# Edge counting: the extra tiles of each 32-node window handled one at a time through two alternating slots, with span rows loaded one window ahead

A Trainium2 kernel in raw Bass, reviewed for correctness before it was run.

## The reference

~~~python
import numpy as np
import jax
import jax.numpy as jnp
def _softmax(x, axis=-1):
    return jax.nn.softmax(x, axis=axis)
def _gelu(x):
    return jax.nn.gelu(x, approximate=True)
def _silu(x):
    return jax.nn.silu(x)
def _sigmoid(x):
    return jax.nn.sigmoid(x)
def _layernorm(x, axis=-1, eps=1e-05):
    m = jnp.mean(x, axis=axis, keepdims=True)
    v = jnp.var(x, axis=axis, keepdims=True)
    return (x - m) / jnp.sqrt(v + eps)
def _scatter_add(tgt, idx, src, axis=0):
    return tgt.at[idx].add(src)
def _segment_sum(src, seg, n):
    return jax.ops.segment_sum(src, seg, n)
kernel_name = 'mk_gnn_resnorm_d4_gnn_r32_e3b3e5'
def setup_inputs(seed: int=0):
    np.random.seed(seed)
    _w = jnp.asarray
    def _rec_inputs():
        import jax
        import jax.numpy as jnp
        _gk = jax.random.key(seed)
        x = -0.000202 + 1 * jax.random.normal(jax.random.fold_in(_gk, 1), (3125, 64), jnp.float32)
        _s = jax.random.randint(jax.random.fold_in(_gk, 2), (50000,), 0, 3125, jnp.int32)
        _d = jax.random.randint(jax.random.fold_in(_gk, 3), (50000,), 0, 3125, jnp.int32)
        _loop = jnp.arange(3125, dtype=jnp.int32)
        src = jnp.concatenate([_s, _d, _loop])
        dst = jnp.concatenate([_d, _s, _loop])
        _o = jnp.argsort(dst, stable=True)
        src = src[_o]
        dst = dst[_o]
        edge_type_8 = jax.random.randint(jax.random.fold_in(_gk, 14), (103125,), 0, 8, jnp.int32)
        node_vec1 = jax.random.uniform(jax.random.fold_in(_gk, 15), (3125, 1), jnp.float32, 0.0, 0.999993)
        return (x, src, dst, edge_type_8, node_vec1)
    x, src, dst, edge_type_8, node_vec1 = _rec_inputs()
    def _L0_gnn_setup():
        import jax, jax.numpy as jnp
        import numpy as np
        EPS = 1e-05
        def _bn(x):
            mu = jnp.mean(x, axis=0, keepdims=True)
            var = jnp.var(x, axis=0, keepdims=True)
            return (x - mu) * jax.lax.rsqrt(var + EPS)
        def _conv(x, src, tgt, norm, W):
            n = x.shape[0]
            agg = x + jax.ops.segment_sum(x[src], tgt, num_segments=n)
            return norm * agg @ W
        def _biconv(x, src, tgt, norm, norm_t, W_out, W_back):
            return _conv(x, src, tgt, norm, W_out) + _conv(x, tgt, src, norm_t, W_back)
        key = jax.random.key(seed)
        ks = jax.random.split(key, 9)
        N, E, C = (3125, 1250000, 64)
        x = jax.random.normal(ks[0], (N, C), dtype=jnp.float32)
        sources = jax.random.randint(ks[1], (E,), 0, N)
        targets = jax.random.randint(ks[2], (E,), 0, N)
        norm = jax.random.uniform(ks[3], (N, 1), dtype=jnp.float32)
        norm_t = jax.random.uniform(ks[4], (N, 1), dtype=jnp.float32)
        std = float(np.sqrt(2.0 / (C + C)))
        W1_out = jax.random.normal(ks[5], (C, C), dtype=jnp.float32) * std
        W1_back = jax.random.normal(ks[6], (C, C), dtype=jnp.float32) * std
        W2_out = jax.random.normal(ks[7], (C, C), dtype=jnp.float32) * std
        W2_back = jax.random.normal(ks[8], (C, C), dtype=jnp.float32) * std
        return {'x': x, 'sources': sources, 'targets': targets, 'norm': norm, 'norm_t': norm_t, 'W1_out': W1_out, 'W1_back': W1_back, 'W2_out': W2_out, 'W2_back': W2_back}
    _L0_gnn_all = _L0_gnn_setup()
    _L0_gnn_in = {k: v for k, v in _L0_gnn_all.items() if k in ('W1_out', 'W1_back', 'W2_out', 'W2_back')}
    del _L0_gnn_all
    def _L1_gnn_setup():
        import jax, jax.numpy as jnp
        import numpy as np
        N_NODES = 50000
        N_EDGES = 25000
        D_IN = 64
        D_HID = 128
        D_OUT = 64
        key = jax.random.key(seed)
        k0, k1, k2, k3 = jax.random.split(key, 4)
        x = jax.random.normal(k0, (N_NODES, D_IN), dtype=jnp.float32)
        edge_index = jax.random.randint(k1, (2, N_EDGES), 0, N_NODES, dtype=jnp.int32)
        W1 = jax.random.normal(k2, (2 * D_IN, D_HID), dtype=jnp.float32) * 0.05
        b1 = jnp.zeros((D_HID,), dtype=jnp.float32)
        W2 = jax.random.normal(k3, (D_HID, D_OUT), dtype=jnp.float32) * 0.05
        b2 = jnp.zeros((D_OUT,), dtype=jnp.float32)
        return {'x': x, 'edge_index': edge_index, 'W1': W1, 'b1': b1, 'W2': W2, 'b2': b2}
    _L1_gnn_all = _L1_gnn_setup()
    _L1_gnn_in = {k: v for k, v in _L1_gnn_all.items() if k in ('W1', 'b1', 'W2', 'b2')}
    del _L1_gnn_all
    def _L2_gnn_setup():
        import jax, jax.numpy as jnp
        import numpy as np
        N, E, D, H, C = (50000, 25000, 64, 2, 64)
        def _transformer_conv(x, src, dst, wq, bq, wk, bk, wv, bv, ws, bs):
            n = x.shape[0]
            q = (x @ wq + bq).reshape(n, H, C)
            k = (x @ wk + bk).reshape(n, H, C)
            v = (x @ wv + bv).reshape(n, H, C)
            qi = q[dst]
            kj = k[src]
            vj = v[src]
            alpha = jnp.einsum('ehc,ehc->eh', qi, kj) / jnp.sqrt(jnp.asarray(C, x.dtype))
            amax = jax.ops.segment_max(alpha, dst, num_segments=n)
            amax = jnp.where(jnp.isfinite(amax), amax, 0.0)
            ex = jnp.exp(alpha - amax[dst])
            denom = jax.ops.segment_sum(ex, dst, num_segments=n)
            a = ex / (denom[dst] + 1e-16)
            out = jax.ops.segment_sum(a[:, :, None] * vj, dst, num_segments=n)
            out = out.mean(axis=1)
            return out + x @ ws + bs
        key = jax.random.key(seed)
        ks = jax.random.split(key, 20)
        x = jax.random.normal(ks[0], (N, D), dtype=jnp.float32)
        edge_index = jax.random.randint(ks[1], (2, E), 0, N, dtype=jnp.int64)
        s = 1.0 / np.sqrt(D)
        def lin(k, din, dout):
            return jax.random.uniform(k, (din, dout), jnp.float32, -s, s)
        inp = {'x': x, 'edge_index': edge_index}
        i = 2
        for l, din in ((1, D), (2, C)):
            for nm, dout in (('wq', H * C), ('wk', H * C), ('wv', H * C), ('ws', C)):
                inp[f'l{l}_{nm}'] = lin(ks[i], din, dout)
                i += 1
                inp[f"l{l}_{nm.replace('w', 'b')}"] = jnp.zeros((dout,), jnp.float32)
        return inp
    _L2_gnn_all = _L2_gnn_setup()
    _L2_gnn_in = {k: v for k, v in _L2_gnn_all.items() if k in ('l1_wq', 'l1_bq', 'l1_wk', 'l1_bk', 'l1_wv', 'l1_bv', 'l1_ws', 'l1_bs', 'l2_wq', 'l2_bq', 'l2_wk', 'l2_bk', 'l2_wv', 'l2_bv', 'l2_ws', 'l2_bs')}
    del _L2_gnn_all
    def _L3_gnn_setup():
        import jax, jax.numpy as jnp
        import numpy as np
        N_NODES = 3125
        N_EDGES = 50000
        DIM = 64
        N_REL = 8
        N_LAYERS = 2
        def _rgcn_layer(x, W, W_root, b, src, dst, edge_type, num_nodes, num_rel):
            h = jnp.einsum('nd,rdf->rnf', x, W)
            msg = h[edge_type, src]
            comb = dst * num_rel + edge_type
            cnt = jax.ops.segment_sum(jnp.ones(src.shape, dtype=x.dtype), comb, num_segments=num_nodes * num_rel)
            norm = 1.0 / jnp.clip(cnt[comb], 1.0)
            agg = jax.ops.segment_sum(msg * norm[:, None], dst, num_segments=num_nodes)
            return agg + x @ W_root + b
        key = jax.random.key(seed)
        ks = jax.random.split(key, 6)
        x = jax.random.normal(ks[0], (N_NODES, DIM), dtype=jnp.float32)
        weight = jax.random.normal(ks[1], (N_LAYERS, N_REL, DIM, DIM), dtype=jnp.float32) * (1.0 / np.sqrt(DIM))
        root = jax.random.normal(ks[2], (N_LAYERS, DIM, DIM), dtype=jnp.float32) * (1.0 / np.sqrt(DIM))
        bias = jnp.zeros((N_LAYERS, DIM), dtype=jnp.float32)
        edge_index = jax.random.randint(ks[3], (2, N_EDGES), 0, N_NODES, dtype=jnp.int32)
        edge_type = jax.random.randint(ks[4], (N_EDGES,), 0, N_REL, dtype=jnp.int32)
        return {'x': x, 'weight': weight, 'root': root, 'bias': bias, 'edge_index': edge_index, 'edge_type': edge_type}
    _L3_gnn_all = _L3_gnn_setup()
    _L3_gnn_in = {k: v for k, v in _L3_gnn_all.items() if k in ('weight', 'root', 'bias')}
    del _L3_gnn_all
    return {'x': x, 'src': src, 'dst': dst, 'edge_type_8': edge_type_8, 'node_vec1': node_vec1, 'L0_gnn_W1_out': _L0_gnn_in['W1_out'], 'L0_gnn_W1_back': _L0_gnn_in['W1_back'], 'L0_gnn_W2_out': _L0_gnn_in['W2_out'], 'L0_gnn_W2_back': _L0_gnn_in['W2_back'], 'L1_gnn_W1': _L1_gnn_in['W1'], 'L1_gnn_b1': _L1_gnn_in['b1'], 'L1_gnn_W2': _L1_gnn_in['W2'], 'L1_gnn_b2': _L1_gnn_in['b2'], 'L2_gnn_l1_wq': _L2_gnn_in['l1_wq'], 'L2_gnn_l1_bq': _L2_gnn_in['l1_bq'], 'L2_gnn_l1_wk': _L2_gnn_in['l1_wk'], 'L2_gnn_l1_bk': _L2_gnn_in['l1_bk'], 'L2_gnn_l1_wv': _L2_gnn_in['l1_wv'], 'L2_gnn_l1_bv': _L2_gnn_in['l1_bv'], 'L2_gnn_l1_ws': _L2_gnn_in['l1_ws'], 'L2_gnn_l1_bs': _L2_gnn_in['l1_bs'], 'L2_gnn_l2_wq': _L2_gnn_in['l2_wq'], 'L2_gnn_l2_bq': _L2_gnn_in['l2_bq'], 'L2_gnn_l2_wk': _L2_gnn_in['l2_wk'], 'L2_gnn_l2_bk': _L2_gnn_in['l2_bk'], 'L2_gnn_l2_wv': _L2_gnn_in['l2_wv'], 'L2_gnn_l2_bv': _L2_gnn_in['l2_bv'], 'L2_gnn_l2_ws': _L2_gnn_in['l2_ws'], 'L2_gnn_l2_bs': _L2_gnn_in['l2_bs'], 'L3_gnn_weight': _L3_gnn_in['weight'], 'L3_gnn_root': _L3_gnn_in['root'], 'L3_gnn_bias': _L3_gnn_in['bias']}
def reference(x, src, dst, edge_type_8, node_vec1, L0_gnn_W1_out, L0_gnn_W1_back, L0_gnn_W2_out, L0_gnn_W2_back, L1_gnn_W1, L1_gnn_b1, L1_gnn_W2, L1_gnn_b2, L2_gnn_l1_wq, L2_gnn_l1_bq, L2_gnn_l1_wk, L2_gnn_l1_bk, L2_gnn_l1_wv, L2_gnn_l1_bv, L2_gnn_l1_ws, L2_gnn_l1_bs, L2_gnn_l2_wq, L2_gnn_l2_bq, L2_gnn_l2_wk, L2_gnn_l2_bk, L2_gnn_l2_wv, L2_gnn_l2_bv, L2_gnn_l2_ws, L2_gnn_l2_bs, L3_gnn_weight, L3_gnn_root, L3_gnn_bias):
    import jax
    import jax.numpy as jnp
    def _L0_gnn_ref(x, sources, targets, norm, norm_t, W1_out, W1_back, W2_out, W2_back):
        import jax, jax.numpy as jnp
        import numpy as np
        EPS = 1e-05
        def _bn(x):
            mu = jnp.mean(x, axis=0, keepdims=True)
            var = jnp.var(x, axis=0, keepdims=True)
            return (x - mu) * jax.lax.rsqrt(var + EPS)
        def _conv(x, src, tgt, norm, W):
            n = x.shape[0]
            agg = x + jax.ops.segment_sum(x[src], tgt, num_segments=n)
            return norm * agg @ W
        def _biconv(x, src, tgt, norm, norm_t, W_out, W_back):
            return _conv(x, src, tgt, norm, W_out) + _conv(x, tgt, src, norm_t, W_back)
        save = x
        h = _bn(jax.nn.relu(x))
        h = _biconv(h, sources, targets, norm, norm_t, W1_out, W1_back)
        h = _bn(jax.nn.relu(h))
        h = _biconv(h, sources, targets, norm, norm_t, W2_out, W2_back)
        return save + h
    def _L1_gnn_ref(x, edge_index, W1, b1, W2, b2):
        import jax, jax.numpy as jnp
        import numpy as np
        N_NODES = 50000
        N_EDGES = 25000
        D_IN = 64
        D_HID = 128
        D_OUT = 64
        row, col = (edge_index[0], edge_index[1])
        x_row = x[row]
        x_col = x[col]
        h = jnp.concatenate([x_row, x_col - x_row], axis=1)
        h = jax.nn.relu(h @ W1 + b1)
        h = h @ W2 + b2
        out = jax.ops.segment_max(h, row, num_segments=x.shape[0])
        out = jnp.where(jnp.isfinite(out), out, jnp.zeros_like(out))
        return out
    def _L2_gnn_ref(x, edge_index, l1_wq, l1_bq, l1_wk, l1_bk, l1_wv, l1_bv, l1_ws, l1_bs, l2_wq, l2_bq, l2_wk, l2_bk, l2_wv, l2_bv, l2_ws, l2_bs):
        import jax, jax.numpy as jnp
        import numpy as np
        N, E, D, H, C = (50000, 25000, 64, 2, 64)
        def _transformer_conv(x, src, dst, wq, bq, wk, bk, wv, bv, ws, bs):
            n = x.shape[0]
            q = (x @ wq + bq).reshape(n, H, C)
            k = (x @ wk + bk).reshape(n, H, C)
            v = (x @ wv + bv).reshape(n, H, C)
            qi = q[dst]
            kj = k[src]
            vj = v[src]
            alpha = jnp.einsum('ehc,ehc->eh', qi, kj) / jnp.sqrt(jnp.asarray(C, x.dtype))
            amax = jax.ops.segment_max(alpha, dst, num_segments=n)
            amax = jnp.where(jnp.isfinite(amax), amax, 0.0)
            ex = jnp.exp(alpha - amax[dst])
            denom = jax.ops.segment_sum(ex, dst, num_segments=n)
            a = ex / (denom[dst] + 1e-16)
            out = jax.ops.segment_sum(a[:, :, None] * vj, dst, num_segments=n)
            out = out.mean(axis=1)
            return out + x @ ws + bs
        src, dst = (edge_index[0], edge_index[1])
        h = _transformer_conv(x, src, dst, l1_wq, l1_bq, l1_wk, l1_bk, l1_wv, l1_bv, l1_ws, l1_bs)
        h = _transformer_conv(h, src, dst, l2_wq, l2_bq, l2_wk, l2_bk, l2_wv, l2_bv, l2_ws, l2_bs)
        return h
    def _L3_gnn_ref(x, weight, root, bias, edge_index, edge_type):
        import jax, jax.numpy as jnp
        import numpy as np
        N_NODES = 3125
        N_EDGES = 50000
        DIM = 64
        N_REL = 8
        N_LAYERS = 2
        def _rgcn_layer(x, W, W_root, b, src, dst, edge_type, num_nodes, num_rel):
            h = jnp.einsum('nd,rdf->rnf', x, W)
            msg = h[edge_type, src]
            comb = dst * num_rel + edge_type
            cnt = jax.ops.segment_sum(jnp.ones(src.shape, dtype=x.dtype), comb, num_segments=num_nodes * num_rel)
            norm = 1.0 / jnp.clip(cnt[comb], 1.0)
            agg = jax.ops.segment_sum(msg * norm[:, None], dst, num_segments=num_nodes)
            return agg + x @ W_root + b
        src, dst = (edge_index[0], edge_index[1])
        num_nodes = x.shape[0]
        num_rel = weight.shape[1]
        for l in range(weight.shape[0]):
            x = _rgcn_layer(x, weight[l], root[l], bias[l], src, dst, edge_type, num_nodes, num_rel)
        return x
    edge_index = jnp.stack([src, dst])
    deg = jnp.maximum(jax.ops.segment_sum(jnp.ones(dst.shape, jnp.float32), dst, num_segments=3125), 1.0)
    deg_isqrt = deg ** (-0.5)
    x = _layernorm(x + _L0_gnn_ref(x, src, dst, deg_isqrt[:, None], node_vec1, L0_gnn_W1_out, L0_gnn_W1_back, L0_gnn_W2_out, L0_gnn_W2_back), axis=-1)
    x = _layernorm(x + _L1_gnn_ref(x, edge_index, L1_gnn_W1, L1_gnn_b1, L1_gnn_W2, L1_gnn_b2), axis=-1)
    x = _layernorm(x + _L2_gnn_ref(x, edge_index, L2_gnn_l1_wq, L2_gnn_l1_bq, L2_gnn_l1_wk, L2_gnn_l1_bk, L2_gnn_l1_wv, L2_gnn_l1_bv, L2_gnn_l1_ws, L2_gnn_l1_bs, L2_gnn_l2_wq, L2_gnn_l2_bq, L2_gnn_l2_wk, L2_gnn_l2_bk, L2_gnn_l2_wv, L2_gnn_l2_bv, L2_gnn_l2_ws, L2_gnn_l2_bs), axis=-1)
    x = _layernorm(x + _L3_gnn_ref(x, L3_gnn_weight, L3_gnn_root, L3_gnn_bias, edge_index, edge_type_8), axis=-1)
    return x
_drawn_inputs = setup_inputs
def setup_inputs(seed=0):
    import zlib
    import numpy as np
    out = dict(_drawn_inputs(seed))
    spreads = {'L1_gnn_b1': (0.0, 0.1),
     'L1_gnn_b2': (0.0, 0.1),
     'L2_gnn_l1_bq': (0.0, 0.8),
     'L2_gnn_l1_bk': (0.0, 0.8),
     'L2_gnn_l1_bv': (0.0, 0.1),
     'L2_gnn_l1_bs': (0.0, 0.1),
     'L2_gnn_l2_bq': (0.0, 0.8),
     'L2_gnn_l2_bk': (0.0, 0.8),
     'L2_gnn_l2_bv': (0.0, 0.1),
     'L2_gnn_l2_bs': (0.0, 0.1),
     'L3_gnn_bias': (0.0, 0.1)}
    factors = {'L2_gnn_l1_wq': 3.784, 'L2_gnn_l1_wk': 3.536, 'L2_gnn_l2_wq': 8.0, 'L2_gnn_l2_wk': 7.583}
    for name, (base, spread) in spreads.items():
        noise = np.random.default_rng([zlib.crc32(name.encode()), seed]).standard_normal(out[name].shape)
        drawn = base * np.exp(spread * noise) if base else spread * noise
        out[name] = jnp.asarray(drawn.astype(out[name].dtype))
    for name, factor in factors.items():
        out[name] = (out[name] * factor).astype(out[name].dtype)
    return out
~~~

## The kernel before

This version passed the check below.

Parts that the change does not touch are left out, as marked.

~~~python
import concourse.bass as bass
from concourse import mybir
from concourse.alu_op_type import AluOpType as ALU
from contextlib import ExitStack, contextmanager
import itertools
F32 = mybir.dt.float32
I32 = mybir.dt.int32
I16 = mybir.dt.int16
F16 = mybir.dt.float16
BF16 = mybir.dt.bfloat16
ACT = mybir.ActivationFunctionType
AX = mybir.AxisListType
ds = bass.ds
P = 128
N = 3125
E = 103125
D = 64
NREL = 8
W = -(-N // P)
NP = W * P
TAIL = N - (W - 1) * P
T = -(-E // P)
CH = -(-T // P)
NT = CH * P
FULL_T = E // P
LAST_T = E - FULL_T * P
G = 4
NO_NODE = 4000.0
CUT = 512
SLICES = [(c, min(CUT, NP - c)) for c in range(0, NP, CUT)]
BW = 3
NB = -(-W // BW)
MAXR = -(-NP // 8)
MINR = 6
NARROW = 16.0
EPS = 1e-5
NEG = -1e30
_serial = itertools.count()
class Own:
    def __init__(self, eng, sem):
        self.eng, self.sem, self.base, self.n = eng, sem, 0, 0
    def at(self, base):
# ... lines 43 to 46 left out
    def wait(self):
        self.eng.wait_ge(self.sem, self.base + self.n)
    def do(self, ins):
        self.did(ins)
        self.wait()
def wait_alone(eng, sem, value, passed):
    eng.wait_ge(sem, value)
    eng.sem_inc(passed, 1)
class Kept:
    def __init__(self, nc):
        self.nc, self.sems = nc, []
    def sem(self, name):
        self.sems.append(self.nc.alloc_semaphore(name))
# ... lines 60 to 65 left out
def allocate(nc, ctx):
    k = Kept(nc)
    def sb(name, shape, dt):
        return ctx.enter_context(nc.sbuf_tensor(name, shape, dt))
# ... lines 70 to 90 left out
    k.cnt_spans = nc.dram_tensor("count_spans", [k.cnt_windows, 4], I32).ap()
    k.table = nc.dram_tensor("window_table", [W, 4], I32).ap()
    k.rounds = nc.dram_tensor("neighbour_rounds", [W, 4], I32).ap()
    k.table_row = sb("table_row", [1, W, 4], I32)
    k.rounds_row = sb("rounds_row", [1, W, 4], I32)
    k.ways = nc.dram_tensor("neighbour_ways", [1, 4], I32).ap()
    k.at = nc.dram_tensor("count_rows", [W, P, NP], BF16).ap()
    k.a = nc.dram_tensor("count_panels", [W, P, W, P], BF16).ap()
    k.q = nc.dram_tensor("edge_q", [NP, 2 * D], F32).ap()
    k.h = nc.dram_tensor("rel_h", [NREL * NP, D], F32).ap()
    return k
def allocate_convolution(nc, ctx, k):
    sb = lambda n, s, d: ctx.enter_context(nc.sbuf_tensor(n, s, d))
# ... lines 104 to 106 left out
def allocate_edges(nc, ctx, k):
    sb = lambda n, s, d: ctx.enter_context(nc.sbuf_tensor(n, s, d))
    k.p = sb("p", [P, W, 2 * D], F32)
def allocate_attention(nc, ctx, k):
    sb = lambda n, s, d: ctx.enter_context(nc.sbuf_tensor(n, s, d))
# ... lines 112 to 114 left out
def prepare(nc, k, x, src, dst, edge_type, node_vec1):
    with ExitStack() as ctx:
        sb = lambda n, s, d: ctx.enter_context(nc.sbuf_tensor(n, s, d))
# ... lines 118 to 133 left out
        tp = [ctx.enter_context(nc.psum_tensor(f"tp{j}", [P, 2 * CUT], F32)) for j in range(3)]
        bc = ctx.enter_context(nc.psum_tensor("bc", [W, CUT], F32))
# ... lines 136 to 194 left out
        def _(v):
# ... lines 196 to 208 left out
            for r in range(NREL):
                own.did(v.tensor_scalar(k.type_hot[:, :, r], typ[:, :], float(r), None, ALU.is_equal))
            v.wait_ge(consts, 8)
            for c in range(2):
# ... lines 213 to 267 left out
def span_tables(nc, k, name, count, nodes, step, least, fixed, table, row_out):
    with ExitStack() as ctx:
        sb = lambda n, s, d: ctx.enter_context(nc.sbuf_tensor(f"{name}_{n}", s, d))
# ... lines 271 to 273 left out
        hit = sb("hit", [count, NT], F32)
        place = sb("place", [count, NT], F32)
        bound = sb("bound", [count, 4], F32)
        ni = sb("ni", [count, 1], I32)
        nf = sb("nf", [count, 1], F32)
        row = sb("row", [count, 4], I32)
        bc = [ctx.enter_context(nc.psum_tensor(f"{name}_bc{j}", [count, 2 * CUT], F32)) for j in range(2)]
        before_ps = ctx.enter_context(nc.psum_tensor(f"{name}_before", [count, CUT], F32))
# ... lines 282 to 285 left out
        def _(pool):
            pool.iota(lo[:, :], pattern=[[0, 1]], base=0, channel_multiplier=nodes,
                      allow_small_or_imprecise_dtypes=True).then_inc(consts, 1)
            pool.iota(hi[:, :], pattern=[[0, 1]], base=nodes - 1, channel_multiplier=nodes,
                      allow_small_or_imprecise_dtypes=True).then_inc(consts, 1)
            pool.iota(place[:, :], pattern=[[1, NT]], base=0, channel_multiplier=0,
                      allow_small_or_imprecise_dtypes=True).then_inc(consts, 1)
        @block.tensor
# ... lines 294 to 303 left out
        def _(v):
# ... lines 305 to 309 left out
            own.do(v.scalar_tensor_tensor(hit[:, :], bc[1][:, 0:NT], hi[:, 0:1], hit[:, :], ALU.is_le, ALU.mult))
            own.do(v.scalar_tensor_tensor(bc[0][:, 0:NT], place[:, :], 1.0, hit[:, :], ALU.add, ALU.mult))
            own.did(v.tensor_reduce(bound[:, 1:2], bc[0][:, 0:NT], AX.X, ALU.max))
            own.do(v.scalar_tensor_tensor(hit[:, :], place[:, :], -float(NT), hit[:, :], ALU.add, ALU.mult))
            own.do(v.tensor_reduce(bound[:, 0:1], hit[:, :], AX.X, ALU.min))
            own.do(v.tensor_scalar(bound[:, 0:1], bound[:, 0:1], float(NT), None, ALU.add))
# ... lines 316 to 324 left out
            own.did(v.memset(row[:, 3:4], 0))
            own.do(v.scalar_tensor_tensor(bound[:, 3:4], lo[:, :], float(fixed) / nodes, bound[:, 0:1],
                                          ALU.mult, ALU.add))
            own.do(v.tensor_scalar(bound[:, 3:4], bound[:, 3:4], -float(NT), None, ALU.add))
# ... lines 329 to 334 left out
        def _(sp):
# ... lines 336 to 339 left out
            sp.wait_ge(stored, 32)
def load_row(eng, row, bounds):
    regs = [eng.alloc_register(f"row_{next(_serial)}") for _ in bounds]
    eng.load(regs, row)
    out = []
    for reg, (lo, hi) in zip(regs, bounds):
        kept = eng.alloc_register(f"row_{next(_serial)}")
        eng.reg_alu(kept, reg, lo, ALU.max)
        out.append(eng.snap(kept, min_val=lo, max_val=hi))
    return out
def window_tiles(eng, k, w):
    return load_row(eng, k.table_row[:, ds(w, 1), 0:3].rearrange("a w c -> a (w c)"), ((0, T), (2 * G, T + 2 * G), (NT - T, NT + W * (T + 2 * G))))
def count_edges(nc, k):
    with ExitStack() as ctx:
        sb = lambda n, s, d: ctx.enter_context(nc.sbuf_tensor(f"cnt_{n}", s, d))
        sem = lambda n: k.sem(f"cnt_{n}")
        SETS = 4
        FIX = k.cnt_fixed
        WC = k.cnt_windows
        LO = NP // 4
        HALF = LO // 2
        high = sb("high", [P, NT], F32)
        iota_l = sb("iota_l", [P, LO], F16)
        iota_k = sb("iota_k", [P, P], F32)
        kbase = sb("kbase", [P, WC], F32)
        pair = sb("pair", [P, NT, 2], F32)
        here = [sb(f"here{u}", [P, P], I16) for u in range(SETS)]
        now = [sb(f"now{u}", [P, FIX, 2], F32) for u in range(SETS)]
        kind = [sb(f"kind{u}", [P, FIX, NREL], BF16) for u in range(SETS)]
        hot_k = sb("hot_k", [P, FIX, P], BF16)
        hot_l = sb("hot_l", [P, FIX, LO], BF16)
        more_k = sb("more_k", [P, SETS, 2, P], BF16)
        more_l = sb("more_l", [P, SETS, 2, LO], BF16)
        rows = [sb(f"rows{u}", [P, LO], BF16) for u in range(SETS)]
        kinds = sb("kinds", [P, WC, NREL], F32)
        fold_i = sb("fold_i", [P, P + 96], F32)
        fold = sb("fold", [P, P + 96], F32)
        ps = [ctx.enter_context(nc.psum_tensor(f"cnt_ps{u}", [P, 2 * CUT], F32)) for u in range(SETS)]
        iotas, own_v, ready, laid, hots, used, more_hots, more_used, copied, folded = map(
            sem, ("iotas", "own", "ready", "laid", "hots", "used", "more_hots", "more_used", "copied", "folded"))
        stored = [sem(f"stored{u}") for u in range(SETS)]
        passed = [sem(f"passed{e}") for e in range(3)]
        block = ctx.enter_context(nc.Block())
        out = k.at.rearrange("w (q n) (h l) -> (w q) (n h) l", q=4, h=4)
        STEPS = FIX // 2
        def spans(eng, w):
            bounds = ((0, T), (FIX + 2, T + FIX + 2), (NT - T, NT + WC * (T + FIX + 2)))
            return [load_row(eng, k.cnt_row[:, ds(w + u, 1), 0:3].rearrange("a w c -> a (w c)"), bounds)
                    for u in range(SETS)]
        @block.gpsimd
        def _(pool):
            for t, step, base, part in ((iota_l, 1, 0, 0), (iota_k, 1, 0, 0), (kbase, P, 0, 0),
                                        (fold_i, -4, 4 * 96, 1)):
                pool.iota(t[:, :], pattern=[[step, t.shape[1]]], base=base, channel_multiplier=part,
                          allow_small_or_imprecise_dtypes=True).then_inc(iotas, 1)
        @block.vector
        def _(v):
            own = Own(v, own_v)
            own.do(v.tensor_scalar(high[:, :], k.src_t[:, :], float(LO), None, ALU.is_ge))
            for n in (2, 3):
                own.do(v.scalar_tensor_tensor(high[:, :], k.src_t[:, :], float(n * LO), high[:, :],
                                              ALU.is_ge, ALU.add))
            own.did(v.scalar_tensor_tensor(pair[:, :, 0], high[:, :], -float(LO), k.src_t[:, :], ALU.mult, ALU.add))
            own.did(v.scalar_tensor_tensor(pair[:, :, 1], k.dst_t[:, :], 4.0, high[:, :], ALU.mult, ALU.add))
            v.wait_ge(iotas, 4)
            own.do(v.tensor_scalar(fold[:, :], fold_i[:, :], 0.0, None, ALU.is_ge))
            own.do(v.scalar_tensor_tensor(fold[:, :], fold_i[:, :], 3.0, fold[:, :], ALU.is_le, ALU.mult))
            v.sem_inc(ready, 1)
            v.sem_inc(more_used, NT + FIX)
            def tile(keys, lows, u, low_at, key_at):
                v.tensor_scalar(keys, here[u][:, :], key_at, None, ALU.is_equal)
                return v.tensor_scalar(lows, iota_l[:, :], low_at, None, ALU.is_equal)
            def fixed(w, u, s):
                v.wait_ge(used, w * STEPS + (u * STEPS + s + 1))
                for j in (2 * s, 2 * s + 1):
                    last = tile(hot_k[:, j, :], hot_l[:, j, :], u, now[u][:, j, 0:1], now[u][:, j, 1:2])
                last.then_inc(hots, 1)
            with v.Fori(0, WC - SETS + 1, SETS) as w:
                rows_ = spans(v, w)
                for u in range(SETS):
                    first, end, place = rows_[u]
                    v.wait_ge(laid, w + u + 1)
                    fixed(w, u, 0)
                    with v.Fori(first + FIX, end, 2) as t0:
                        v.wait_ge(more_used, t0 + place)
                        for j in range(2):
                            t = t0 + j
                            last = tile(more_k[:, u, j, :], more_l[:, u, j, :], u,
                                        pair[:, ds(t, 1), 0], pair[:, ds(t, 1), 1])
                        last.then_inc(more_hots, 2)
                    for s in range(1, STEPS):
                        fixed(w, u, s)
        @block.tensor
        def _(pe):
            pe.sem_inc(used, STEPS)
            pe.sem_inc(more_hots, NT + FIX)
            pe.wait_ge(ready, 1)
            def tile(u, keys, lows, kinds_, fresh):
                for c in range(2):
                    pe.matmul(ps[u][:, c * CUT:c * CUT + HALF], keys, lows[:, c * HALF:(c + 1) * HALF],
                              start=fresh, stop=True, skip_group_check=True)
                return pe.matmul(ps[u][:, CUT + HALF:CUT + HALF + NREL], keys, kinds_, start=False, stop=True,
                                 skip_group_check=True)
            def fixed(w, u, s):
                pe.wait_ge(hots, w * STEPS + (u * STEPS + s + 1))
                for j in (2 * s, 2 * s + 1):
                    last = tile(u, hot_k[:, j, :], hot_l[:, j, :], kind[u][:, j, :], j == 0)
                last.then_inc(used, 1)
            with pe.Fori(0, WC - SETS + 1, SETS) as w:
                rows_ = spans(pe, w)
                for u in range(SETS):
                    first, end, place = rows_[u]
                    pe.wait_ge(copied, w + u + 1)
                    fixed(w, u, 0)
                    with pe.Fori(first + FIX, end, 2) as t0:
                        pe.wait_ge(more_hots, t0 + place + 2)
                        for j in range(2):
                            last = tile(u, more_k[:, u, j, :], more_l[:, u, j, :],
                                        k.type_hot[:, ds(t0 + j, 1), :].rearrange("p a r -> p (a r)"), False)
                        last.then_inc(more_used, 2)
                    for s in range(1, STEPS):
                        fixed(w, u, s)
            pe.wait_ge(copied, WC + SETS)
            for q in range(4):
                last = pe.matmul(ps[0][:, 0:W * NREL], fold[:, 96 - 32 * q:96 - 32 * q + P],
                                 kinds[:, :, :].rearrange("p (w q) r -> p q w r", q=4)[:, q, :, :],
                                 start=(q == 0), stop=(q == 3))
            last.then_inc(folded, 1)
        @block.scalar
        def _(act):
            act.sem_inc(copied, SETS)
            for u in range(SETS):
                act.sem_inc(stored[u], 16)
            act.wait_ge(ready, 1)
            def lay(w, u, first):
                act.activation(now[u][:, :, :], pair[:, ds(first, FIX), :], ACT.Copy)
                act.activation(kind[u][:, :, :], k.type_hot[:, ds(first, FIX), :], ACT.Copy)
                act.activation(here[u][:, :], iota_k[:, :], ACT.Identity, bias=kbase[:, ds(w, 1)]).then_inc(laid, 1)
            def keep(w, u):
                act.wait_ge(used, w * STEPS + ((u + 2) * STEPS))
                act.wait_ge(stored[u], w * 4 + 16)
                act.activation(kinds[:, ds(w + u, 1), :].rearrange("p a r -> p (a r)"),
# ... lines 482 to 485 left out
            def lay_next(w, u):
                row = k.cnt_row[:, w + u:w + u + 1, 0:1] if isinstance(w, int) else k.cnt_row[:, ds(w + u, 1), 0:1]
                lay(w + u, u % SETS, load_row(act, row.rearrange("a w c -> a (w c)"), ((0, T),))[0])
            for u in range(2):
                lay_next(0, u)
            with act.Fori(0, WC - 2 * SETS + 1, SETS) as w:
                for u in range(SETS):
                    keep(w, u)
                    lay_next(w, u + 2)
            for u in range(SETS):
                keep(WC - SETS, u)
                if u < 2:
                    lay_next(WC - SETS, u + 2)
            act.wait_ge(folded, 1)
            act.activation(k.cnt8[:, :, :], ps[0][:, 0:W * NREL].rearrange("p (w r) -> p w r", r=NREL), ACT.Copy)
        @block.sync
        def _(sp):
            with sp.Fori(0, WC - SETS + 1, SETS) as w:
                for u in range(SETS):
                    sp.wait_ge(copied, w + (u + 1 + SETS))
                    sp.dma_start(out[ds(w + u, 1)].rearrange("a p l -> p (a l)"), rows[u][:, :]
                                 ).then_inc(stored[u], 16)
            for u in range(SETS):
                sp.wait_ge(stored[u], 16 + 16 * (WC // SETS))
def turn_nodes(nc, k, source, func, name):
    with ExitStack() as ctx:
        sem = lambda n: k.sem(n)
        ps = ctx.enter_context(nc.psum_tensor(f"{name}_ps", [D, 7 * CUT], F32))
# ... lines 514 to 530 left out
def conv_features(nc, k, w_out, w_back, name):
    with ExitStack() as ctx:
        sb = lambda n, s, d: ctx.enter_context(nc.sbuf_tensor(f"{name}_{n}", s, d))
# ... lines 534 to 541 left out
        ps = ctx.enter_context(nc.psum_tensor(f"{name}_ps", [P, 7 * CUT], F32))
# ... lines 543 to 594 left out
def conv_sums(nc, k, first, name):
    with ExitStack() as ctx:
        sb = lambda n, s, d: ctx.enter_context(nc.sbuf_tensor(f"{name}_{n}", s, d))
# ... lines 598 to 603 left out
        by_src = ctx.enter_context(nc.psum_tensor(f"{name}_src", [P, 4 * CUT], F32))
        by_dst = [ctx.enter_context(nc.psum_tensor(f"{name}_dst{u}", [P, CUT], F32)) for u in range(2)]
        tps = [ctx.enter_context(nc.psum_tensor(f"{name}_t{u}", [P, 2 * CUT], BF16)) for u in range(2)]
# ... lines 607 to 613 left out
        GRP = [(b, min(8, W - b)) for b in range(0, W, 8)]
        NG = len(GRP)
        def windows(eng, body):
            with eng.Fori(0, W - 1, 2) as w:
                body(w, 0)
                body(w + 1, 1)
            body(W - 1, 0)
        @block.sync
        def _(sp):
            def load(w, u):
                sp.wait_ge(summed, w + 1)
                sp.dma_start(rows[u][:, :], k.at[ds(w, 1), :, :].rearrange("w p n -> p (w n)")
                             ).then_inc(rows_in[u], 16)
                if not first:
                    sp.dma_start(panel[u][:, :, :], k.a[ds(w, 1), :, :, :].rearrange("w p k d -> p (w k) d")
                                 ).then_inc(panel_in[u], 16)
# ... lines 630 to 719 left out
def conv_result(nc, k, name):
    with ExitStack() as ctx:
        sb = lambda n, s, d: ctx.enter_context(nc.sbuf_tensor(f"{name}_{n}", s, d))
# ... lines 723 to 746 left out
def add_and_norm(nc, k, scale, name):
    with ExitStack() as ctx:
        sb = lambda n, s, d: ctx.enter_context(nc.sbuf_tensor(f"{name}_{n}", s, d))
# ... lines 750 to 776 left out
def edge_features(nc, k, w1, b1):
    with ExitStack() as ctx:
        sb = lambda n, s, d: ctx.enter_context(nc.sbuf_tensor(f"ef_{n}", s, d))
# ... lines 780 to 790 left out
        ps = [ctx.enter_context(nc.psum_tensor(f"ef_ps{u}", [P, CUT], F32)) for u in range(4)]
        pt = [ctx.enter_context(nc.psum_tensor(f"ef_pt{u}", [W, CUT], F32)) for u in range(3)]
# ... lines 793 to 796 left out
        H = 2 * D
        PAIRS = [(w, min(2, W - w)) for w in range(0, W, 2)]
# ... lines 799 to 866 left out
def edge_maxima(nc, k, w2, b2, narrow):
    with ExitStack() as ctx:
        name = "en" if narrow else "ew"
        sb = lambda n, s, d: ctx.enter_context(nc.sbuf_tensor(f"{name}_{n}", s, d))
        sem = lambda n: k.sem(f"{name}_{n}")
        H = 2 * D
        F = 4
        SLOTS = 4
        RING = 2 * MAXR
        BLOCKS = [(c, min(BW * P, NP - c)) for c in range(0, NP, BW * P)]
        THIRD = -(-NB // 3)
        CW = 16 * NB if narrow else NP
# ... lines 879 to 895 left out
        tps = [ctx.enter_context(nc.psum_tensor(f"{name}_t{u}", [P, F * P], F32)) for u in range(2)]
        ops = [ctx.enter_context(nc.psum_tensor(f"{name}_o{u}", [P, CUT], F32)) for u in range(2)]
# ... lines 898 to 905 left out
        block = ctx.enter_context(nc.Block())
        def once(eng):
            at = 0 if narrow else 1
            return eng.If(eng.value_load(k.ways[0:1, at:at + 1], min_val=0, max_val=1) > 0)
        def window_rounds(eng, w):
            return load_row(eng, k.rounds_row[:, ds(w, 1), 0:2].rearrange("a w c -> a (w c)"), ((MINR, MAXR + 1), (0, W * (MAXR + 1))))
        def all_rounds(eng):
            rounds, before = window_rounds(eng, W - 1)
            return rounds + before
        @block.sync
        def _(sp):
            with once(sp):
# ... lines 918 to 920 left out
                with sp.Fori(0, W) as w:
                    sp.wait_ge(raw_free, w + 1)
                    sp.dma_start(raw[:, ds(w % 2, 1), :].rearrange("p u (a d) -> p (u a) d", d=P),
                                 k.a[:, :, ds(w, 1), :].rearrange("a p k d -> p a (k d)")).then_inc(raw_in, 16)
                    wait_alone(sp, raw_in, w * 16 + 16, passed[3])
        @block.gpsimd
        def _(pool):
            with once(pool):
# ... lines 929 to 932 left out
                with pool.Fori(0, all_rounds(pool), 2) as g:
                    def lay(i):
                        if i % 2 == 0:
                            wait_alone(pool, found, g + i // 2 + 1, passed[0])
                        wait_alone(pool, taken, g * 2 + i + 1, passed[0])
                        o = i % 2 * F
                        pool.tensor_copy(now[i][:, :], numbers[:, ds(g // 2 % (RING // 2), 1), i // 2, o:o + F]
                                         .rearrange("p a e -> p (a e)")).then_inc(now_ok, 1)
                    lay(0)
                    for i in range(SLOTS):
                        if i + 1 < SLOTS:
                            lay(i + 1)
                        wait_alone(pool, now_ok, g * 2 + i + 1, passed[0])
                        for j in range(F):
                            pool.indirect_dma_start(
# ... lines 948 to 951 left out
        def _(v):
            with once(v):
# ... lines 954 to 960 left out
                own.did(v.tensor_scalar(has[:, :], k.uniq[:, :], 0.0, None, ALU.is_gt))
                wait_alone(v, own_v, own.base + own.n, passed[1])
                v.wait_ge(consts, 33)
                begun = own.base + own.n
                def search(w, piece):
# ... lines 966 to 969 left out
                    if part == 0:
                        cols = slice(blocks.start * BW * P, min(NP, blocks.stop * BW * P))
                        v.wait_ge(raw_in, (w + 1) * 16)
                        y.did(v.scalar_tensor_tensor(left[:, cols],
                                                     raw[:, ds(w % 2, 1), cols].rearrange("p a c -> p (a c)"), 0.0,
                                                     place[:, cols], ALU.is_gt, ALU.mult))
                        wait_alone(v, own_y, y.base + y.n, passed[1])
                        if third == 2:
                            v.sem_inc(raw_free, 1)
# ... lines 979 to 984 left out
                    for b in blocks:
# ... lines 986 to 990 left out
                        else:
                            o = (part // 2 * NB + b) * 8
                            y.did(v.max(cand[:, o:o + 8], row))
                    wait_alone(v, own_y, y.base + y.n, passed[1])
                PIECES = 12
                def take(w, g):
                    x.at(g * 6 + w)
                    x.did(v.tensor_copy(work[:, :], cand[:, :]))
                    wait_alone(v, own_x, x.base + x.n, passed[1])
                def find(w, g):
                    x.at(g * 6 + w + 1)
# ... lines 1002 to 1025 left out
                def open_(w, g):
                    own.at(g * 4 + w * 3 + begun)
                    own.did(v.memset(best[:, :], -3.0e38))
                    wait_alone(v, own_v, own.base + own.n, passed[1])
                def close(w, g):
                    own.at(g * 4 + w * 3 + (begun + 1))
                    own.do(v.tensor_tensor(best[:, :], best[:, :], b2s[:, :], ALU.add))
                    own.did(v.tensor_scalar(k.z[:, ds(w, 1), :].rearrange("p a d -> p (a d)"), best[:, :],
                                            has[:, ds(w, 1)], None, ALU.mult))
                    wait_alone(v, own_v, own.base + own.n, passed[1])
                @contextmanager
                def loop(a, b):
                    with v.If(b > a):
                        with v.Fori(a, b) as r:
                            yield r
                def window(w, before, following, after):
                    rounds, start = window_rounds(v, w)
                    if following:
# ... lines 1044 to 1147 left out
def attention_features(nc, k, wq, bq, wk, bk, wv, bv, ws, bs, name):
    with ExitStack() as ctx:
        sb = lambda n, s, d: ctx.enter_context(nc.sbuf_tensor(f"{name}_{n}", s, d))
        sem = lambda n: k.sem(f"{name}_{n}")
        H = 2 * D
        KV = H + D
        wqk = sb("wqk", [D + 1, 2, H], F32)
        wvs = sb("wvs", [D + 1, KV], F32)
        qk = [ctx.enter_context(nc.psum_tensor(f"{name}_qk{u}", [P, CUT], F32)) for u in range(4)]
        vs = [ctx.enter_context(nc.psum_tensor(f"{name}_vs{u}", [P, CUT], F32)) for u in range(4)]
# ... lines 1158 to 1161 left out
        VS = [(w, min(2, W - w)) for w in range(0, W, 2)]
# ... lines 1163 to 1200 left out
def attention(nc, k, name):
    with ExitStack() as ctx:
        sb = lambda n, s, d: ctx.enter_context(nc.sbuf_tensor(f"{name}_{n}", s, d))
        sem = lambda n: k.sem(f"{name}_{n}")
        NS = len(SLICES)
        UNIT = [(b, min(2, W - b)) for b in range(0, W, 2)]
        NU = len(UNIT)
        CHUNK = [(0, 3), (3, 7), (7, 10), (10, NU)]
        NC = len(CHUNK)
        chunk_of = [c for c, (a, b) in enumerate(CHUNK) for _ in range(a, b)]
        def slot(j):
            return j % 2 if j < CHUNK[0][1] else (j + 1) % 2
        def slot_before(j):
# ... lines 1214 to 1227 left out
        sps = [[ctx.enter_context(nc.psum_tensor(f"{name}_s{u}{h}", [P, CUT], F32)) for h in range(2)]
               for u in range(2)]
        tps = [ctx.enter_context(nc.psum_tensor(f"{name}_t{u}", [P, CUT], F32)) for u in range(2)]
        ops = [ctx.enter_context(nc.psum_tensor(f"{name}_o{u}", [P, CUT], F32)) for u in range(2)]
# ... lines 1232 to 1238 left out
        block = ctx.enter_context(nc.Block())
        def windows(eng, body):
            body(0, 0, True)
            with eng.Fori(1, W - 2, 2) as w:
# ... lines 1243 to 1277 left out
        def _(act):
# ... lines 1279 to 1295 left out
            def take_out(w, u):
                act.wait_ge(summed, (w + 1) * NU + 2)
                act.wait_ge(backed, w + 1)
                act.activation(out_t[:, :], ops[u][:, 0:P], ACT.Copy).then_inc(outed, 1)
            def window(w, u, following):
                for c, (a, b) in enumerate(CHUNK):
                    if c == 0:
# ... lines 1303 to 1317 left out
        def _(pe):
# ... lines 1319 to 1361 left out
            NEXT = {0: 2, 1: 3, 3: 4, 5: 5, 7: 6}
            def window(w, u, following):
                more = not (isinstance(w, int) and w == W - 1)
                if more:
# ... lines 1366 to 1380 left out
        def _(v):
# ... lines 1382 to 1401 left out
            TOP = 3
# ... lines 1403 to 1424 left out
            FINISH = 5
# ... lines 1426 to 1428 left out
            find_top(0, 0)
            def window(w, u, following):
                more = not (isinstance(w, int) and w == W - 1)
                def veils(*which):
# ... lines 1433 to 1450 left out
def relation_features(nc, k, weight, root, bias, name):
    with ExitStack() as ctx:
        sb = lambda n, s, d: ctx.enter_context(nc.sbuf_tensor(f"{name}_{n}", s, d))
# ... lines 1454 to 1456 left out
        ps = [ctx.enter_context(nc.psum_tensor(f"{name}_ps{u}", [P, CUT], F32)) for u in range(6)]
        rs = [ctx.enter_context(nc.psum_tensor(f"{name}_rs{u}", [P, CUT], F32)) for u in range(2)]
# ... lines 1459 to 1499 left out
def relation_sums(nc, k, name):
    with ExitStack() as ctx:
        sb = lambda n, s, d: ctx.enter_context(nc.sbuf_tensor(f"{name}_{n}", s, d))
        sem = lambda n: k.sem(f"{name}_{n}")
        SLOTS = 2 * G
# ... lines 1505 to 1512 left out
        ps = ctx.enter_context(nc.psum_tensor(f"{name}_ps", [P, 2, CUT], F32))
        gat = [sem(f"gat{j}") for j in range(SLOTS)]
        passed = [sem(f"passed{e}") for e in range(3)]
        now_ok, arrived, spread, multiplied, read, own_v = map(
            sem, ("now_ok", "arrived", "spread", "multiplied", "read", "own"))
        block = ctx.enter_context(nc.Block())
        def last_place(eng):
            _, end, place = window_tiles(eng, k, W - 1)
            return end + place
        @block.scalar
        def _(act):
            act.sem_inc(now_ok, NT)
            with act.Fori(0, W) as w:
                first, end, place = window_tiles(act, k, w)
                with act.Fori(first, end, G) as t0:
                    at = act.snap(t0 + place)
                    half = act.snap(at // G % 2)
                    for j in range(G):
                        act.wait_ge(arrived, at + j + 1)
                        act.activation(now[:, ds(half * G + j, 1)], k.msg_row[:, ds(t0 + j, 1)],
                                       ACT.Copy).then_inc(now_ok, 1)
            wait_alone(act, arrived, last_place(act) + SLOTS, passed[1])
            act.sem_inc(now_ok, SLOTS)
        @block.gpsimd
        def _(pool):
            with pool.Fori(NT, last_place(pool), SLOTS) as n:
                for j in range(SLOTS):
                    wait_alone(pool, spread, n + j + 1, passed[0])
                    wait_alone(pool, now_ok, n + j + 1, passed[0])
                    pool.indirect_dma_start(
                        out=got[:, j, :], out_offset=None, in_=k.h[:, :],
                        in_offset=bass.IndirectOffsetOnAxis(ap=now[:, j:j + 1], axis=0)).then_inc(gat[j], 16)
        @block.sync
        def _(sp):
            sp.sem_inc(arrived, NT + SLOTS)
            gathered = sp.alloc_register(f"{name}_gathered")
            sp.reg_mov(gathered, 16)
            with sp.Fori(NT, last_place(sp), SLOTS) as n:
                here_ = sp.snap(gathered, min_val=16)
                for j in range(SLOTS):
                    sp.wait_ge(gat[j], here_)
# ... lines 1554 to 1556 left out
        def _(v):
# ... lines 1558 to 1561 left out
            begun = own.n
            def tiles(t0, place):
                at = v.snap(t0 + place)
                half = v.snap(at // G % 2)
                for j in range(G):
                    if j % 2 == 0:
                        v.wait_ge(multiplied, at + j + 2)
                        v.tensor_tensor(hot[:, j:j + 2, :], here[:, :].unsqueeze(1).broadcast_to([P, 2, P]),
                                        k.dst_t[:, ds(t0 + j, 2)].unsqueeze(2).broadcast_to([P, 2, P]),
                                        ALU.is_equal)
                    v.wait_ge(arrived, at + j + 1 + SLOTS)
                    v.tensor_tensor(typed[j][:, :, :],
                                    got[:, ds(half * G + j, 1), :].broadcast_to([P, NREL, D]),
                                    k.type_hot[:, ds(t0 + j, 1), :].rearrange("p a r -> p (a r)")
                                    .unsqueeze(2).broadcast_to([P, NREL, D]), ALU.mult).then_inc(spread, 1)
            def finish(w, end_place, opened):
# ... lines 1578 to 1586 left out
                own.did(v.tensor_tensor(z, z, total[:, :], ALU.add))
                wait_alone(v, own_v, own.base + own.n, passed[2])
            def window(w, finish_before):
                first, end, place = window_tiles(v, k, w)
                if finish_before:
                    v.wait_ge(spread, first + place + SLOTS)
                own.at(w * 4 + (begun if not finish_before else begun - 3))
                own.did(v.tensor_scalar(here[:, :], k.iota_p[:, :], k.wbase[:, ds(w, 1)], None, ALU.add))
                wait_alone(v, own_v, own.base + own.n, passed[2])
                tiles(first, place)
                if finish_before:
                    finish(w - 1, first + place, 1)
                with v.Fori(first + G, end, G) as t0:
                    tiles(t0, place)
                return end + place
            window(0, False)
            with v.Fori(1, W - 1) as w:
                window(w, True)
            complete = window(W - 1, True)
            finish(W - 1, complete, 0)
        @block.tensor
        def _(pe):
            pe.sem_inc(multiplied, NT + G)
            pe.sem_inc(read, 2)
            def tiles(w, at, fresh):
                for j in range(G):
                    pe.wait_ge(spread, at + j + 1 + SLOTS)
                    pe.matmul(ps[:, ds(w % 2, 1), :].rearrange("p a c -> p (a c)"), hot[:, j, :],
                              typed[j][:, :, :].rearrange("p r d -> p (r d)"),
                              start=fresh and j == 0, stop=True, skip_group_check=True).then_inc(multiplied, 1)
            with pe.Fori(0, W) as w:
                first, end, place = window_tiles(pe, k, w)
                pe.wait_ge(read, w + 1)
                tiles(w, pe.snap(first + place), True)
                with pe.Fori(first + G, end, G) as t0:
                    tiles(w, pe.snap(t0 + place), False)
def store_nodes(nc, k, out):
    with ExitStack() as ctx:
        stored = k.sem("out_stored")
        block = ctx.enter_context(nc.Block())
        @block.sync
        def _(sp):
            sp.dma_start(out[0:(W - 1) * P, :].rearrange("(w p) d -> p w d", p=P),
                         k.x[:, 0:W - 1, :]).then_inc(stored, 16)
            sp.dma_start(out[(W - 1) * P:N, :], k.x[0:TAIL, W - 1, :]).then_inc(stored, 16)
            sp.wait_ge(stored, 32)
def build(nc, x, src, dst, edge_type_8, node_vec1, *rest):
    weights, out = rest[:-1], rest[-1]
    with ExitStack() as ctx:
        k = allocate(nc, ctx)
        prepare(nc, k, x, src, dst, edge_type_8, node_vec1)
        span_tables(nc, k, "cnt_spans", k.cnt_windows, 32, 2, k.cnt_fixed // 2 + 1, k.cnt_fixed, k.cnt_spans, k.cnt_row)
        count_edges(nc, k)
        with ExitStack() as own:
            allocate_convolution(nc, own, k)
            for n, (a, b) in enumerate((weights[0:2], weights[2:4])):
                turn_nodes(nc, k, k.z if n else k.x, ACT.Relu, f"c{n}t")
                conv_features(nc, k, a, b, f"c{n}f")
                conv_sums(nc, k, n == 0, f"c{n}s")
                conv_result(nc, k, f"c{n}r")
            add_and_norm(nc, k, 2.0, "n0")
        k.clear_semaphores()
        with ExitStack() as own:
            allocate_edges(nc, own, k)
            turn_nodes(nc, k, k.x, ACT.Copy, "et")
            edge_features(nc, k, weights[4], weights[5])
            for narrow in (True, False):
                edge_maxima(nc, k, weights[6], weights[7], narrow)
            add_and_norm(nc, k, 1.0, "n1")
        k.clear_semaphores()
        with ExitStack() as own:
            allocate_attention(nc, own, k)
            for n in range(2):
# ... lines 1660 to 1671 left out
_INS = ['x', 'src', 'dst', 'edge_type_8', 'node_vec1', 'L0_gnn_W1_out', 'L0_gnn_W1_back', 'L0_gnn_W2_out',
# ... lines 1673 to 1676 left out
def kernel(**inputs):
# ... lines 1678 to 1680 left out
    from concourse.bass_utils import run_bass_kernel_spmd as _run
    nc = _bacc.Bacc("TRN2", target_bir_lowering=False, num_devices=1)
    arrays, args = {}, []
    for name in _INS:
        a = _np.ascontiguousarray(inputs[name])
        arrays[f"in_{name}"] = a
        args.append(nc.dram_tensor(f"in_{name}", a.shape, _mybir.dt.from_np(a.dtype), kind="ExternalInput").ap())
    args.append(nc.dram_tensor("out_0", (N, D), _mybir.dt.float32, kind="ExternalOutput").ap())
    build(nc, *args)
    r = _run(nc, [arrays], core_ids=[0])
    return r.results[0]["out_0"]
~~~

## The change

Each 32-node window counts a fixed number of edge tiles plus a data-dependent rest, which used to go in pairs, so a window with one extra tile paid for two. The rest now runs tile by tile: the span table is built with step 1 and at least `cnt_fixed + 1` tiles. VectorE fills one slot of `more_k`/`more_l` while TensorE multiplies from the other. Each engine reads the next window's span row in the middle of the current window instead of loading four rows at the head of the loop.

~~~diff
--- before.py
+++ after.py
@@ -381,12 +381,11 @@
         passed = [sem(f"passed{e}") for e in range(3)]
         block = ctx.enter_context(nc.Block())
         out = k.at.rearrange("w (q n) (h l) -> (w q) (n h) l", q=4, h=4)
         STEPS = FIX // 2
-        def spans(eng, w):
-            bounds = ((0, T), (FIX + 2, T + FIX + 2), (NT - T, NT + WC * (T + FIX + 2)))
-            return [load_row(eng, k.cnt_row[:, ds(w + u, 1), 0:3].rearrange("a w c -> a (w c)"), bounds)
-                    for u in range(SETS)]
+        def span(eng, w):
+            bounds = ((0, T), (FIX + 1, T + FIX + 1), (NT - T, NT + WC * (T + FIX + 1)))
+            return load_row(eng, k.cnt_row[:, ds(w, 1), 0:3].rearrange("a w c -> a (w c)"), bounds)
         @block.gpsimd
         def _(pool):
             for t, step, base, part in ((iota_l, 1, 0, 0), (iota_k, 1, 0, 0), (kbase, P, 0, 0),
                                         (fold_i, -4, 4 * 96, 1)):
@@ -404,9 +403,9 @@
             v.wait_ge(iotas, 4)
             own.do(v.tensor_scalar(fold[:, :], fold_i[:, :], 0.0, None, ALU.is_ge))
             own.do(v.scalar_tensor_tensor(fold[:, :], fold_i[:, :], 3.0, fold[:, :], ALU.is_le, ALU.mult))
             v.sem_inc(ready, 1)
-            v.sem_inc(more_used, NT + FIX)
+            v.sem_inc(more_used, NT + FIX + 1)
             def tile(keys, lows, u, low_at, key_at):
                 v.tensor_scalar(keys, here[u][:, :], key_at, None, ALU.is_equal)
                 return v.tensor_scalar(lows, iota_l[:, :], low_at, None, ALU.is_equal)
             def fixed(w, u, s):
@@ -414,21 +413,24 @@
                 for j in (2 * s, 2 * s + 1):
                     last = tile(hot_k[:, j, :], hot_l[:, j, :], u, now[u][:, j, 0:1], now[u][:, j, 1:2])
                 last.then_inc(hots, 1)
             with v.Fori(0, WC - SETS + 1, SETS) as w:
-                rows_ = spans(v, w)
+                following = span(v, w)
                 for u in range(SETS):
-                    first, end, place = rows_[u]
+                    first, end, place = following
                     v.wait_ge(laid, w + u + 1)
                     fixed(w, u, 0)
-                    with v.Fori(first + FIX, end, 2) as t0:
-                        v.wait_ge(more_used, t0 + place)
-                        for j in range(2):
-                            t = t0 + j
-                            last = tile(more_k[:, u, j, :], more_l[:, u, j, :], u,
-                                        pair[:, ds(t, 1), 0], pair[:, ds(t, 1), 1])
-                        last.then_inc(more_hots, 2)
-                    for s in range(1, STEPS):
+                    with v.Fori(first + FIX, end) as t:
+                        at = v.snap(t + place)
+                        v.wait_ge(more_used, at)
+                        slot = v.snap(at % 2)
+                        tile(more_k[:, u, ds(slot, 1), :].rearrange("p a n -> p (a n)"),
+                             more_l[:, u, ds(slot, 1), :].rearrange("p a n -> p (a n)"), u,
+                             pair[:, ds(t, 1), 0], pair[:, ds(t, 1), 1]).then_inc(more_hots, 1)
+                    fixed(w, u, 1)
+                    if u + 1 < SETS:
+                        following = span(v, w + u + 1)
+                    for s in range(2, STEPS):
                         fixed(w, u, s)
         @block.tensor
         def _(pe):
             pe.sem_inc(used, STEPS)
@@ -445,20 +447,24 @@
                 for j in (2 * s, 2 * s + 1):
                     last = tile(u, hot_k[:, j, :], hot_l[:, j, :], kind[u][:, j, :], j == 0)
                 last.then_inc(used, 1)
             with pe.Fori(0, WC - SETS + 1, SETS) as w:
-                rows_ = spans(pe, w)
+                following = span(pe, w)
                 for u in range(SETS):
-                    first, end, place = rows_[u]
+                    first, end, place = following
                     pe.wait_ge(copied, w + u + 1)
                     fixed(w, u, 0)
-                    with pe.Fori(first + FIX, end, 2) as t0:
-                        pe.wait_ge(more_hots, t0 + place + 2)
-                        for j in range(2):
-                            last = tile(u, more_k[:, u, j, :], more_l[:, u, j, :],
-                                        k.type_hot[:, ds(t0 + j, 1), :].rearrange("p a r -> p (a r)"), False)
-                        last.then_inc(more_used, 2)
-                    for s in range(1, STEPS):
+                    with pe.Fori(first + FIX, end) as t:
+                        at = pe.snap(t + place)
+                        wait_alone(pe, more_hots, at + 1, passed[0])
+                        slot = pe.snap(at % 2)
+                        tile(u, more_k[:, u, ds(slot, 1), :].rearrange("p a n -> p (a n)"),
+                             more_l[:, u, ds(slot, 1), :].rearrange("p a n -> p (a n)"),
+                             k.type_hot[:, ds(t, 1), :].rearrange("p a r -> p (a r)"), False).then_inc(more_used, 1)
+                    fixed(w, u, 1)
+                    if u + 1 < SETS:
+                        following = span(pe, w + u + 1)
+                    for s in range(2, STEPS):
                         fixed(w, u, s)
             pe.wait_ge(copied, WC + SETS)
             for q in range(4):
                 last = pe.matmul(ps[0][:, 0:W * NREL], fold[:, 96 - 32 * q:96 - 32 * q + P],
@@ -1634,9 +1640,9 @@
     weights, out = rest[:-1], rest[-1]
     with ExitStack() as ctx:
         k = allocate(nc, ctx)
         prepare(nc, k, x, src, dst, edge_type_8, node_vec1)
-        span_tables(nc, k, "cnt_spans", k.cnt_windows, 32, 2, k.cnt_fixed // 2 + 1, k.cnt_fixed, k.cnt_spans, k.cnt_row)
+        span_tables(nc, k, "cnt_spans", k.cnt_windows, 32, 1, k.cnt_fixed + 1, k.cnt_fixed, k.cnt_spans, k.cnt_row)
         count_edges(nc, k)
         with ExitStack() as own:
             allocate_convolution(nc, own, k)
             for n, (a, b) in enumerate((weights[0:2], weights[2:4])):
~~~

## The check

The check is the build for the chip, then a run in the instruction-level simulator with its race detector on. The run must end, and the outputs must be finite and agree with the reference within bounds. The ways it can end:

A. it passes
B. a data race: two accesses to the same memory (SBUF, PSUM or DRAM) that nothing orders, a PSUM bank conflict among them
C. a semaphore race: a wait that different increments can meet, or an increment or clear that is not ordered with a wait and can change what the wait sees
D. deadlock or hang: instructions wait on each other for ever, whether the build finds the cycle, the simulator stops, or the run times out
E. NaN or inf turns up in an output or on the way
F. wrong values: finite, but they differ from the reference by more than the check allows
G. a read of memory that was never written or still holds another tile's data, or an access out of bounds
H. the build refuses the kernel: no space, an operand or instruction that the hardware rules do not allow, or a check of the builder such as low-precision accumulation
I. the chip stops the program with an error

## The review, before the run

**Numbering of the extra tiles.** `span_tables` sets `bound[:, 3:4]` to `w*fixed + first - NT`. The lines that finish `place` are not shown. The old waits fit `place = NT + (tiles before) - w*FIX - first`. Then `t + place` at `t = first + FIX` is NT + FIX + n, where n is the running number of the extra tile over all windows. With step 1 and least `FIX + 1`, a window makes `end - first - FIX` trips, at least one, and n rises by one per trip.

**`more_used` (TensorE to VectorE).**
- It starts at `NT + FIX + 1` and rises by 1 per tile, on that tile's last matmul.
- VectorE waits for `at` = NT+FIX+n, so n-1 tiles are consumed, which are tiles 0 to n-2.
- Tile n writes slot `at % 2`, last used no later than tile n-2.
- Tiles 0 and 1 pass on the initial value. The extra 1 is what two slots need, and no more.

**`more_hots` (VectorE to TensorE).**
- It starts at `NT + FIX`. The second `tensor_scalar` of each tile adds 1.
- TensorE waits for `at + 1`, so tile n is complete.
- Both engines compute the same `at` from the same row, so the slot parity agrees across windows too. The `u` index separates windows further.
- Run-ahead of two increments meets a `>=` wait fed by one in-order engine.

**`passed[0]`.** `wait_alone` only increments it, and no shown code waits on it. The wait holds TensorE's sequencer before the matmuls are dispatched.

**`hots` and `used`.** Steps still number `w*STEPS + u*STEPS + s`. The loop body runs step 0, extras, step 1, the load, then `range(2, STEPS)`, so every step runs once on both engines. This needs STEPS >= 2. About 1056 edges per window is a little over 8 tiles, so `FIX` should be near 8 and STEPS near 4.

**PSUM.** `keep` waits for `used` at `(w+u+2)*STEPS`, which is reached only after the window's last fixed step. The extras lie before step 1, so they precede it. Four `ps` tensors of two banks fill the eight banks, and `copied` still guards reuse. The `start` flags are unchanged.

**`here`, `now`, `kind`.** They are rewritten for window X only after `keep` of window X-2. The set's earlier user is X-4, which is finished by then.

**Deadlock.** Both engines follow the same order: fixed 0, extras, remaining fixed steps. VectorE's wait for extra n depends only on earlier extras, whose inputs it has already produced. No cycle appears.

**Bounds.**
- T = 806 and NT = 896. `first` is at most 805, since the last tile, padded with 4000, hits the empty windows 98 and 99.
- `end` is at most 805 + FIX + 1, inside the declared `T + FIX + 1` and well under 896.
- `place` is at least NT - T = 90, so `at` is positive and `at % 2` lies in 0..1.
- The last prefetch reads row `w + 3` <= 99.

**Values.** A surplus tile carries keys outside the window, so its one-hot rows are zero and add nothing to counts or kinds. A full window is covered, because `end` is still the larger of the real end and the least one. With step 1 the hidden rounding should reduce to the count itself under any sensible ceiling formula.

**Build.** A dynamic slot now stands in the `tensor_scalar` outputs and in both matmul operands, and `lows` is sliced again after the rearrange. These are ordinary offsets in dim 1 or later, with partitions untouched. Three live row values replace twelve, which more than pays for `at` and `slot`.

**Least trusted place:** the two-slot handshake in the extras loop, meaning the start value `NT + FIX + 1` together with `at % 2`, because it rests on the partly hidden `place` arithmetic for odd counts. By the numbers above it closes.

Chances: A 84%, B 4%, C 3%, D 3%, E 0.5%, F 2%, G 1%, H 2%, I 0.5%.

Forecast: A.

## The result

The version passed the check. It also gave the right result on a Trainium2 chip.

## Which parts matter

Each of these was run through the same check:

- the change without its part at lines 408 to 408 (from `v.sem_inc(more_used, NT + FIX)`) of the kernel before: passed the check

## Why

**Handshake on the two slots.** Let n number the extra tiles from 0 over all windows. If the first `at` is NT + FIX + c, the two runs fix c:
- VectorE waits with `v.wait_ge(more_used, at)`. TensorE waits with `wait_alone(pe, more_hots, at + 1, passed[0])`.
- `more_hots` starts at `NT + FIX`. With c = -1 the first TensorE wait would be met before any tile was made, and the matmul would be unordered with the fill.
- With the part at line 408 left out, `more_used` also starts at `NT + FIX`. With c = 1 the first VectorE wait would then need a consumed tile that TensorE could not reach. That variant passed, so c = 0.

So `at` = NT + FIX + n. This agrees with the partly printed `place` arithmetic, where window w forms `w*fixed + first - NT`, presumably to subtract it in the lines not printed. Each window makes `end - first - FIX` trips, and n must run on without gaps across windows for the waits to be met in turn.

**What the start value does.** With `v.sem_inc(more_used, NT + FIX + 1)`, VectorE fills tile n once n - 1 tiles are consumed, which are tiles 0 to n-2. Tile n takes slot `at % 2`, whose previous user is at latest tile n-2. With `NT + FIX`, all n earlier tiles must be consumed. The two engines then alternate on the extras and the second slot buys nothing, but nothing breaks: the run without the part passed. The added 1 is therefore room for overlap, not a condition for correctness.

Slips to either side, not run:
- `NT + FIX + 2` would let tile n overwrite tile n-2 while TensorE may still read it, which is a data race where both tiles belong to one window, that is, in a window with three or more extras; across windows the index `u` keeps them apart.
- `NT + FIX - 1` would stop VectorE at its first extra. In code order VectorE stands before its first `more_hots` increment and TensorE at its first `more_hots` wait. VectorE waits for TensorE to consume, and TensorE waits for VectorE to fill.

**Same slot on both engines.** Both compute `at` from the same `k.cnt_row` row and take `at % 2`. Each extra raises each semaphore by exactly 1, on the second `tensor_scalar` and on the last of the tile's three matmuls. A left-over increment of 2 on `more_hots` would have let TensorE read an unfilled slot (not run).

**PSUM results are complete before they are copied.** `keep` waits for `used` to reach `(w + u + 2) * STEPS`. Since `used` starts at STEPS, this means all fixed steps of that window are done. The extras stand between `fixed(w, u, 0)` and `fixed(w, u, 1)` on TensorE, so they precede the last fixed step. Moving the extras behind the last step would have left them outside this wait (not run). The clearing matmul is in step 0 (`j == 0`), so every extra adds to sums begun in its own window. The Trainium skill, page "PSUM — Partial Sum Buffer", says that such a first matmul clears the written bits of its whole bank. `kinds_` shares the second bank and follows it.

**Rows loaded late.** `following = span(v, w + u + 1)` runs only for `u + 1 < SETS` and after the extras loop of window u has used `first`, `end` and `place`. The largest row is 96 + 3 = 99, with 100 windows.

**Table and loops agree.** `span_tables` now gets step 1 and least `k.cnt_fixed + 1`, which matches a loop of stride 1 with at least one trip.

**Not settled.** The rounding code in `span_tables` and the value of `FIX` are not printed. `fixed(w, u, 1)` needs STEPS of at least 2. No run left out `wait_alone`, the late row load or the new table arguments, so their separate need is unknown.

## On a chip

The full version also gave the right result on a Trainium2 chip, so little is left open for these inputs; no chip result is shown for the variant without the part at line 408. For the two slots, other inputs and other timings rest on the code's two waits, `more_used` at `at` and `more_hots` at `at + 1`.

## The review in hindsight

The forecast was right. The deciding step was "VectorE waits for `at` = NT+FIX+n, so n-1 tiles are consumed, which are tiles 0 to n-2", joined with "Tile n writes slot `at % 2`, last used no later than tile n-2". It put numbers on both semaphores and matched them with the depth of the buffer. The PSUM step was also sound: it compared `keep`'s wait with the place of the extras before step 1.

The review named the start value as the least trusted place. One thing was left unsaid: that value is an upper limit for two slots, not the least that works. With `NT + FIX` the first VectorE wait is still met, as the run with the part left out shows, and by the wait's arithmetic the engines merely alternate. Working out the value on each side would have separated the race side from the slow but correct value and from the deadlock side.

## What to carry to other kernels

When a loop changes from filling a pair per trip to alternating single slots, recount three things together: the start credit of the "free" semaphore, the increment per trip and the slot's parity. Write the wait as "tiles consumed before tile n" and compare it with the last user of that slot. Check each neighbouring credit as well: here one credit less still passed, because it only removes overlap. Check too that work moved inside the loop still precedes the increment that the reader of the result waits for.
